# A change to a kernel

A Trainium2 kernel in raw Bass. Each change is traced through the code before it is run; then its result is given, and at the end why.

## The inputs

From the reference program:

~~~python
kernel_name = 'mk_flamingo_gated_d4_seqx_r8_309f21'
~~~

The reference program's inputs, by name, type and shape:

~~~text
x: float32 [2, 512, 128]
ctx_1024: float32 [2, 77, 128]
mask_Bx1xSxS2_if1: int32 [2, 1, 512, 77]
g_xattn: float32 [4]
g_ffn: float32 [4]
L0_xattn_w_sim: float32 [384]
L0_xattn_b_sim: float32 [1]
L0_xattn_W_qv: float32 [512, 128]
L0_xattn_b_qv: float32 [128]
L0_ffn_w1_shared: float32 [128, 512]
L0_ffn_w2_shared: float32 [512, 128]
L0_ffn_w1_routed: float32 [8, 128, 512]
L0_ffn_w2_routed: float32 [8, 512, 128]
L0_ffn_w_router: float32 [128, 8]
L1_xattn_Wq: float32 [128, 1024]
L1_xattn_Wk: float32 [128, 1024]
L1_xattn_Wv: float32 [128, 1024]
L1_xattn_Wo: float32 [1024, 128]
L1_ffn_w1: float32 [512, 128]
L1_ffn_b1: float32 [512]
L1_ffn_w2: float32 [128, 512]
L1_ffn_b2: float32 [128]
L2_xattn_Wq: float32 [128, 128]
L2_xattn_Wk: float32 [128, 128]
L2_xattn_Wv: float32 [128, 128]
L2_xattn_Wo: float32 [128, 128]
L2_xattn_bo: float32 [128]
L2_ffn_w_gate: float32 [512, 128]
L2_ffn_w_up: float32 [512, 128]
L2_ffn_w_down: float32 [128, 512]
L3_xattn_Wq: float32 [128, 128]
L3_xattn_bq: float32 [128]
L3_xattn_Wk: float32 [128, 128]
L3_xattn_bk: float32 [128]
L3_xattn_Wv: float32 [128, 128]
L3_xattn_bv: float32 [128]
L3_ffn_Wr: float32 [128, 8]
L3_ffn_br: float32 [8]
L3_ffn_W1: float32 [8, 128, 512]
L3_ffn_b1: float32 [8, 512]
L3_ffn_W2: float32 [8, 512, 128]
L3_ffn_b2: float32 [8, 128]
~~~

## The kernel

This version passes the check below. Parts that the changes do not touch are left out, as marked.

~~~python
from contextlib import ExitStack
import numpy as np
import concourse.bass as bass
from concourse import mybir
ALU = mybir.AluOpType
ACT = mybir.ActivationFunctionType
F32 = mybir.dt.float32
BF16 = mybir.dt.bfloat16
I32 = mybir.dt.int32
U32 = mybir.dt.uint32
AX = mybir.AxisListType.X
RMAX = bass.bass_isa.ReduceOp.max
RADD = bass.bass_isa.ReduceOp.add
P = 128
B, SEQ, D = 2, 512, 128
TB = SEQ // P
T = B * TB
R = 77
E = 8
FF = 512
C = FF // P
H = 16
HR = H * R
CH = -(-HR // P)
HB = 512 // R
HEADS = [(h, min(h + HB, H)) for h in range(0, H, HB)]
DH1, DH2 = 64, D // H
NK1 = H * DH1 // P
HALVES = [(h0, h1) for half in (0, H // 2) for h0, h1 in ((half, half + HB), (half + HB, half + H // 2))]
TCH = [(c, min(c + 4, CH)) for c in range(0, CH, 4)]
EPS = 1e-5
MAGIC = 1.5 * 2.0 ** 23
MASKED = -(2.0 ** 100)
GUESS = 1593268703.0
QP = 127.0
LAYERS = ["L0x", "L0f", "L1x", "L1f", "L2x", "L2f", "L3x", "L3f"]
class Ring:
    def __init__(self, banks, full, free, keys):
        self.banks, self.full_sems, self.free_sems = banks, full, free
        self.use = {k: (i % len(banks), i // len(banks)) for i, k in enumerate(keys)}
        assert len(self.use) == len(keys)
    def bank(self, key):
        return self.banks[self.use[key][0]]
    def full(self, key):
        return self.full_sems[self.use[key][0]]
# ... lines 46 to 48 left out
        return self.use[key][1] > 0
    def freed_before(self, key):
        return self.free(key), self.use[key][1]
    def filled(self, key):
        return self.full(key), self.use[key][1] + 1
    def freed(self, key):
# ... lines 55 to 75 stand in the diff
            o.append(("y0", b, e))
    for layer in ("L1x", "L2x"):
        t += [("lnT", layer, b) for b in range(B)]
        if layer == "L2x":
            s += [("q2", b) for b in range(B)]
        s += [(layer, n, i) for n in range(T) for i in range(len(HEADS))]
        for n in range(T):
            t += [("pT", layer, n, i) for i in range(len(TCH))]
# ... lines 84 to 87 left out
        if layer == "L1x":
# ... lines 89 to 95 left out
    t += [("lnT", "L3x", b) for b in range(B)]
# ... lines 97 to 99 left out
    t += [("lnT", "L3f", b) for b in range(B)]
# ... lines 101 to 105 left out
def program(nc, a, out):
    ctx = ExitStack()
    with ctx:
# ... lines 109 to 113 left out
        ctx_rows = sb("ctx_rows", [R, B, D])
# ... lines 115 to 118 left out
        wqv0 = sb("wqv0", [P, 4, D])
        row_bqv0 = sb("row_bqv0", [1, D])
        row_bo2 = sb("row_bo2", [1, D])
        row_bv3 = sb("row_bv3", [1, D])
        w_router = sb("w_router", [P, E])
        experts = sb("experts", [P, E + 1, 2, FF])
        wqT1 = sb("wqT1", [P, H * DH1 // P, D])
        wkv1 = sb("wkv1", [P, 2, H * DH1])
        wo1 = sb("wo1", [P, H * DH1 // P, D])
# ... lines 128 to 139 left out
        ident = sb("ident", [P, P])
        identb = sb("identb", [P, P], BF16)
        ones = sb("ones", [P, P])
        iota8 = sb("iota8", [P, E])
        headmask = sb("headmask", [P, H])
        inv_seq = sb("inv_seq", [P, 1])
        G = sb("G", [P, 8])
        m0 = sb("m0", [P, B, R])
        cb0 = sb("cb0_row", [1, B * R])
        m1 = sb("m1", [P, B, HR])
        n1 = sb("n1", [P, B, CH, D])
        kv2T = sb("kv2T", [P, 2, B * R])
        k2blk = sb("k2blk", [P, B, H, R])
        v2 = sb("v2", [P, B, CH, D])
        k3T = sb("k3T", [P, B * R])
        m3 = sb("m3", [P, B * R])
        cb3 = sb("cb3_row", [1, B * R])
        v3 = sb("v3", [R, B, D])
        penalty = sb("penalty", [P, T, R], BF16)
# ... lines 159 to 169 left out
        ln = sb("ln", [P, T, D])
        lnT = sb("lnT", [P, T, P])
        lnTf = lnT[:, :, :].rearrange("p t n -> p (t n)")
        att = sb("att", [P, B, TB, R])
        attT = sb("attT", [R, B, TB * P])
        amax = sb("amax", [P, B, TB])
        asum = sb("asum", [P, B, TB])
        hqT = sb("hqT", [P, B, TB * P])
        prodT = sb("prodT", [P, B, TB * P])
        bat = sb("bat", [P, B, 12])
        wb0 = sb("wb0", [P, B, D])
# ... lines 181 to 184 left out
        tw = sb("tw", [P, B, 4, TB])
# ... lines 186 to 189 left out
        pr = sb("pr", [P, 3, HR])
# ... lines 191 to 212 left out
        mask = att[:, :, :, :].rearrange("p b t r -> p (b t) r").bitcast(I32)
# ... lines 214 to 224 left out
        banks = [ctx.enter_context(nc.psum_tensor(f"bank{i}", [P, 512], F32)) for i in range(8)]
# ... lines 226 to 229 left out
        S = ring("S", banks[0:4], s_keys)
        TR = ring("T", banks[4:6], t_keys)
        O = ring("O", banks[6:8], o_keys)
# ... lines 233 to 235 left out
        def loaded(name):
            return ld_sem[name], 16 * DMAS[name]
        const_ready = sem("const_ready")
# ... lines 239 to 241 left out
        m0_ready = sem("m0_ready")
        v2T_ready = sem("v2T_ready")
        pen_ready = sem("pen_ready")
# ... lines 245 to 249 left out
        att_exp = sem("att_exp")
        att_ready = sem("att_ready")
        bmax_ready = sem("bmax_ready")
        bmax_all = sem("bmax_all")
        bat_sub = sem("bat_sub")
        bat_exp = sem("bat_exp")
        prod_ready = sem("prod_ready")
        wb0_ready = sem("wb0_ready")
        gap_ready = sem("gap_ready")
        gap_exp = sem("gap_exp")
# ... lines 260 to 275 left out
        def lnT_done(layer, b):
            return TR.freed(("lnT", layer, b))
        def pT_read(layer, n):
            if n % TB == TB - 1:
                return O.filled((layer, n // TB))
# ... lines 281 to 284 left out
        def _(sp):
            def ld(name, dst, src):
                sp.dma_start(dst, src).then_inc(ld_sem[name], 16)
            xr = a["x"].rearrange("b (t p) d -> p (b t) d", p=P)
            ld("x0", x[:, 0:TB, :], xr[:, 0:TB, :])
            ld("ctx", ctxT[:, :, :], a["ctxT"])
            ld("ctx", simw[:, :], a["simw"])
            ld("x1", x[:, TB:T, :], xr[:, TB:T, :])
# ... lines 293 to 305 stand in the diff
            ld("l3x", b3x[:, :], a["b3x"])
            ld("l3x", row_bv3[:, :], a["bv3"])
            for k in range(E + 1):
                ld(f"expert{k}", experts[:, k, 0, :], a["w1_0"][:, k, :])
                ld(f"expert{k}", experts[:, k, 1, :], a["w2_0"][:, k, :])
            ld("l1f", fw1[:, :], a["fw1"])
            ld("l1f", fw2[:, :, :], a["fw2"])
            ld("l1f", fb1[:, :], a["fb1"])
            ld("l1f", b2_1[:, :], a["b2_1"].partition_broadcast(P))
            ld("l2f", fw_gu[:, :, :], a["fw_gu"])
            ld("l2f", fw_d[:, :, :], a["fw_d"])
            ld("l3f", wr3[:, :], a["wr3"])
            ld("l3f", br3[:, :], a["br3"])
            ld("l3f", b1_3[:, :, :], a["b1_3"])
            sp.wait_ge(*O.filled(("y0", B - 1, E)))
            ld("l3f", experts[:, 0:E, 0, :], a["w1_3"])
            ld("l3f", experts[:, 0:E, 1, :], a["w2_3"])
            sp.wait_ge(*O.filled(("L1x", B - 1)))
            ld("l3f", b2_flat, a["b2_3"])
# ... lines 325 to 330 left out
        def _(pool):
            pool.dma_start(gates[:, 0:4], a["g_xattn"].partition_broadcast(P)).then_inc(ld_sem["gates"], 16)
            pool.dma_start(gates[:, 4:8], a["g_ffn"].partition_broadcast(P)).then_inc(ld_sem["gates"], 16)
            pool.memset(ident[:, :], 0.0).then_inc(pool_step, 1)
            pool.memset(headmask[:, :], 1.0).then_inc(pool_step, 1)
            pool.memset(ones[:, :], 1.0)
            pool.memset(inv_seq[:, :], 1.0 / SEQ)
            pool.iota(iota8[:, :], pattern=[[1, E]], base=0, channel_multiplier=0,
                      allow_small_or_imprecise_dtypes=True).then_inc(const_ready, 1)
            pool.wait_ge(pool_step, 2)
            pool.affine_select(out=ident[:, :], in_=ident[:, :], compare_op=ALU.not_equal, fill=1.0,
                               base=0, pattern=[[-1, P]], channel_multiplier=1).then_inc(const_ready, 1)
            pool.affine_select(out=headmask[:, :], in_=headmask[:, :], compare_op=ALU.is_ge, fill=0.0,
                               base=0, pattern=[[-DH2, H]], channel_multiplier=1).then_inc(pool_step, 1)
            pool.wait_ge(pool_step, 3)
            pool.affine_select(out=headmask[:, :], in_=headmask[:, :], compare_op=ALU.is_ge, fill=0.0,
                               base=DH2 - 1, pattern=[[DH2, H]], channel_multiplier=-1).then_inc(const_ready, 1)
            pool.wait_ge(const_ready, 2)
            pool.tensor_copy(identb[:, :], ident[:, :]).then_inc(const_ready, 1)
            for b in range(B):
                pool.wait_ge(bmax_ready, b + 1)
                pool.partition_all_reduce(bat[:, b, 1:2], bat[:, b, 0:1], P, RMAX).then_inc(bmax_all, 1)
# ... lines 353 to 355 left out
            def normalise(layer):
                for n in range(T):
                    pool.wait_ge(p_recip, T * (layer == "L2x") + n + 1)
                    v = pr[:, n % 3, :].rearrange("p (h r) -> p h r", h=H)
                    pool.tensor_tensor(v, v, psums[:, n % 3, 1, :].unsqueeze(2).to_broadcast([P, H, R]),
                                       ALU.mult).then_inc(p_ready, 1)
            normalise("L1x")
# ... lines 363 to 368 left out
        def _(act):
            def copy_out(ring_, key, dst, src):
                act.wait_ge(*ring_.filled(key))
                act.activation(dst, src, ACT.Copy).then_inc(ring_.free(key), 1)
            def copy_chunks(key, dst, c0, c1):
                bank = TR.bank(key)
                act.wait_ge(*TR.filled(key))
                full = min(c1, HR // P)
                ins = act.activation(dst[:, c0:full, :],
                                     bank[:, 0:(full - c0) * P].rearrange("p (c k) -> p c k", k=P), ACT.Copy)
                if full < c1:
                    ins = act.activation(dst[0:HR - full * P, full, :],
                                         bank[0:HR - full * P, (full - c0) * P:(full - c0 + 1) * P], ACT.Copy)
                ins.then_inc(TR.free(key), 1)
            def transposed(layer, b):
                copy_out(TR, ("lnT", layer, b), lnTf[:, b * SEQ:b * SEQ + SEQ], TR.bank(("lnT", layer, b))[:, :])
            def quantised(layer, b):
                copy_out(TR, ("xqT", layer, b), xqT[:, b * SEQ:b * SEQ + SEQ],
# ... lines 387 to 392 stand in the diff
                    copy_out(S, ("kv1", w, i), kv1T[:, w, 3 * i:3 * i + n, :],
                             S.bank(("kv1", w, i))[:, 0:n * B * R].rearrange("p (c r) -> p c r", c=n))
# ... lines 395 to 400 stand in the diff
                for i, (h0, h1) in enumerate(HALVES):
# ... lines 402 to 407 stand in the diff
            act.activation(k3T[:, :], S.bank("k3")[:, 0:B * R], ACT.Identity, bias=b3x[:, 1:2]).then_inc(S.free("k3"), 1)
            act.wait_ge(*S.filled("m3"))
            act.activation(cb3[:, :], S.bank("m3")[0:1, B * R:2 * B * R], ACT.Copy)
# ... lines 411 to 436 stand in the diff
                        key = ("h0", b, k, c)
                        act.wait_ge(*S.filled(key))
# ... lines 439 to 444 stand in the diff
                base = T * (layer == "L2x")
                def exps(n):
                    act.wait_ge(*S.freed((layer, n, len(HEADS) - 1)))
                    act.activation(pr[:, n % 3, :], pr[:, n % 3, :], ACT.Exp, scale=scale).then_inc(p_exp, 1)
                if layer == "L2x":
                    for b in range(B):
                        copy_out(S, ("q2", b), q2T[:, b, :], S.bank(("q2", b))[:, :])
                exps(0)
                for n in range(T):
# ... lines 454 to 457 left out
                    for i, (c0, c1) in enumerate(TCH):
                        copy_chunks(("pT", layer, n, i), prT[:, n % 2, :, :], c0, c1)
                    if layer == "L2x" and n == TB:
                        copy_out(O, ("L2x", 0), o2T[:, 0, :], O.bank(("L2x", 0))[:, :])
                if layer == "L2x":
                    copy_out(O, ("L2x", 1), o2T[:, 1, :], O.bank(("L2x", 1))[:, :])
            transposed("L1x", 1)
            attention("L1x", DH1 ** -0.5)
# ... lines 466 to 468 left out
            for b in range(B):
                for c in range(C):
                    key = ("h1", b, c)
                    act.wait_ge(*S.filled(key))
# ... lines 473 to 479 left out
            for n in range(T + 1):
                if n < T:
                    act.wait_ge(tscale_ready, n // TB + 1)
                    if n >= 2:
                        act.wait_ge(*S.freed(("up", n - 2)))
                    act.wait_ge(*S.filled(("gate", n)))
                    act.activation(silu[:, n % 2, :], S.bank(("gate", n))[:, :], ACT.Silu,
                                   scale=tsc[:, 2, n:n + 1]).then_inc(S.free(("gate", n)), 1)
                if n >= 1:
                    m = n - 1
                    copy_out(TR, ("guT", m), guT[:, m, :, :],
                             TR.bank(("guT", m))[:, :].bitcast(BF16)[:, 0:FF].rearrange("p (c k) -> p c k", c=C))
            for b in range(B):
                transposed("L3x", b)
            for b in range(B):
                act.wait_ge(*S.freed(("s3", b)))
                act.activation(att[:, b, :, :], att[:, b, :, :], ACT.Exp, scale=D ** -0.5).then_inc(att_exp, 1)
            for b in range(B):
                copy_out(TR, ("aT3", b), attT[:, b, :], TR.bank(("aT3", b))[0:R, :])
            for b in range(B):
                transposed("L3f", b)
            for b in range(B):
                act.wait_ge(pick_ready, b + 1)
                for c in range(C):
                    key = ("h3", b, c)
                    act.wait_ge(*S.filled(key))
# ... lines 506 to 508 left out
        def _(pe):
            def acquire(ring_, key):
                if ring_.reused(key):
                    pe.wait_ge(*ring_.freed_before(key))
                return ring_.bank(key)
            def transpose_rows(layer, b):
                key = ("lnT", layer, b)
                bank = acquire(TR, key)
                pe.wait_ge(*ln_done(layer, b))
                for t in range(TB):
                    ins = pe.transpose(bank[:, t * P:t * P + P], ln[:, b * TB + t, :], ident[:, :])
                ins.then_inc(TR.full(key), 1)
            def transpose_quantised(layer, b):
                key = ("xqT", layer, b)
                bank = acquire(TR, key)[:, :].bitcast(BF16)
# ... lines 524 to 526 left out
                ins.then_inc(TR.full(key), 1)
            def transpose_chunks(key, src, c0, c1, id_):
                bank = acquire(TR, key)
                for c in range(c0, c1):
                    n = min(P, HR - c * P)
                    ins = pe.transpose(bank[0:n, (c - c0) * P:(c - c0 + 1) * P], src[:, c * P:c * P + n], id_[:, :])
                ins.then_inc(TR.full(key), 1)
# ... lines 534 to 539 stand in the diff
                    bank = acquire(S, ("kv1", w, i))
                    for c in range(3 * i, min(3 * i + 3, NK1)):
                        ins = pe.matmul(bank[:, (c - 3 * i) * B * R:(c - 3 * i + 1) * B * R],
                                        wkv1[:, w, c * P:c * P + P], ctxTf, start=True, stop=True)
                    ins.then_inc(S.full(("kv1", w, i)), 1)
            def per_head(name, b, w, weight):
                for i, (h0, h1) in enumerate(HALVES):
                    key = (name, b, i)
                    bank = acquire(S, key)
                    pe.wait_ge(*S.freed(("kv1", w, 2)))
                    for h in range(h0, h1):
                        p0, c = DH1 * (h // NK1), h % NK1
                        ins = pe.matmul(bank[:, (h - h0) * R:(h - h0 + 1) * R], weight[p0:p0 + DH1, c, :],
                                        kv1T[p0:p0 + DH1, w, c, b * R:b * R + R], start=True, stop=True)
# ... lines 554 to 565 stand in the diff
            pe.matmul(bank[:, B * R:2 * B * R], w2x[:, 2, :], ctxTf, start=True, stop=True).then_inc(S.full("kv2"), 1)
            pe.wait_ge(*loaded("l3x"))
            bank = acquire(S, "k3")
            pe.matmul(bank[:, 0:B * R], w3x[:, 1, :], ctxTf, start=True, stop=True).then_inc(S.full("k3"), 1)
            bank = acquire(S, "m3")
            pe.wait_ge(*S.freed("k3"))
            pe.matmul(bank[:, 0:B * R], w3x[:, 0, :], k3T[:, :], start=True, stop=True)
            pe.matmul(bank[0:1, B * R:2 * B * R], b3x[:, 0:1], k3T[:, :], start=True, stop=True).then_inc(S.full("m3"), 1)
            bank = acquire(S, "v3")
            for b in range(B):
# ... lines 576 to 636 stand in the diff
                    pe.matmul(bank[:, :], experts[:, k, 0, c * P:c * P + P], lnTf[:, b * SEQ:b * SEQ + SEQ],
                              start=True, stop=True).then_inc(S.full(("h0", b, k, c)), 1)
            def expert_down(b, k):
                bank = acquire(O, ("y0", b, k))
                pe.wait_ge(*S.freed(("h0", b, k, C - 1)))
                for t in range(TB):
                    for c in range(C):
                        ins = pe.matmul(bank[:, t * D:t * D + D], hT[:, (b * (E + 1) + k) % 2, c, t * P:t * P + P],
                                        experts[:, k, 1, c * P:c * P + P], start=(c == 0), stop=(c == C - 1))
                ins.then_inc(O.full(("y0", b, k)), 1)
            order = [(b, k) for b in range(B) for k in range(E + 1)]
            for i, (b, k) in enumerate(order):
                if b == 0:
                    pe.wait_ge(*loaded(f"expert{k}"))
# ... lines 651 to 656 stand in the diff
            def attention(layer):
                def scores(n):
                    for i, (h0, h1) in enumerate(HEADS):
                        key = (layer, n, i)
                        bank = acquire(S, key)
                        o = bank[:, 0:(h1 - h0) * R]
                        if layer == "L1x":
                            ins = pe.matmul(o, lnT[:, n, :], m1[:, n // TB, h0 * R:h1 * R], start=True, stop=True)
                        else:
                            pe.matmul(o, q2T[:, n // TB, n % TB * P:(n % TB + 1) * P],
                                      k2blk[:, n // TB, h0:h1, :], start=True, stop=False)
                            ins = pe.matmul(o.rearrange("p (h r) -> p h r", h=h1 - h0), identb[:, :],
                                            penalty[:, n, :].unsqueeze(1).to_broadcast([P, h1 - h0, R]),
                                            start=False, stop=True)
                        ins.then_inc(S.full(key), 1)
                def weighted(n):
                    key = (layer, n // TB)
                    bank = acquire(O, key) if n % TB == 0 else O.bank(key)
                    o = bank[:, n % TB * P:(n % TB + 1) * P]
                    pe.wait_ge(*TR.freed(("pT", layer, n, len(TCH) - 1)))
                    for c in range(CH):
                        k = min(P, HR - c * P)
                        w, v = prT[0:k, n % 2, c, :], (n1 if layer == "L1x" else v2)[0:k, n // TB, c, :]
                        l, r = (w, v) if layer == "L1x" else (v, w)
                        ins = pe.matmul(o, l, r, start=(c == 0), stop=(c == CH - 1))
                    ins.then_inc(O.full(key) if n % TB == TB - 1 else pT_used, 1)
                def project(b):
                    bank = acquire(O, ("o2", b))
                    pe.wait_ge(*O.freed(("L2x", b)))
                    for t in range(TB):
                        o = bank[:, t * D:t * D + D]
                        pe.matmul(o, o2T[:, b, t * P:t * P + P], w2x[:, 3, :], start=True, stop=False)
                        ins = pe.matmul(o, ones[0:1, :], row_bo2[:, :], start=False, stop=True)
                    ins.then_inc(O.full(("o2", b)), 1)
                if layer == "L2x":
                    for b in range(B):
                        bank = acquire(S, ("q2", b))
                        pe.wait_ge(*lnT_done("L2x", b))
                        pe.matmul(bank[:, :], w2x[:, 0, :], lnTf[:, b * SEQ:b * SEQ + SEQ],
                                  start=True, stop=True).then_inc(S.full(("q2", b)), 1)
                    pe.wait_ge(pen_ready, 1)
                    pe.wait_ge(*S.freed(("q2", 1)))
                else:
                    for b in range(B):
                        pe.wait_ge(*lnT_done("L1x", b))
                scores(0)
                scores(1)
                for n in range(T):
# ... lines 705 to 711 left out
                    for i, (c0, c1) in enumerate(TCH):
                        transpose_chunks(("pT", layer, n, i), pr[:, n % 3, :], c0, c1, ident)
# ... lines 714 to 721 left out
            for b in range(B):
                pe.wait_ge(*TR.freed(("xqT", "L1f", b)))
# ... lines 724 to 741 left out
            for n in range(T + 2):
                if n < T:
                    if n % TB == 0:
                        pe.wait_ge(*TR.freed(("xqT", "L2f", n // TB)))
# ... lines 746 to 749 left out
                if 1 <= n <= T:
# ... lines 751 to 755 left out
                    ins.then_inc(TR.full(("guT", m)), 1)
                if n >= 2:
# ... lines 758 to 760 left out
                    pe.wait_ge(*TR.freed(("guT", m)))
# ... lines 762 to 768 left out
            for b in range(B):
                bank = acquire(S, ("s3", b))
                pe.wait_ge(*lnT_done("L3x", b))
# ... lines 772 to 776 left out
            for b in range(B):
                bank = acquire(TR, ("aT3", b))
                pe.wait_ge(att_ready, B + b + 1)
                for t in range(TB):
                    ins = pe.transpose(bank[0:R, t * P:t * P + P], att[:, b, t, :], ident[:, :])
                ins.then_inc(TR.full(("aT3", b)), 1)
            for b in range(B):
                bank = acquire(O, ("L3x", b))
                pe.wait_ge(*TR.freed(("aT3", b)))
# ... lines 786 to 791 left out
            pe.wait_ge(*loaded("l3f"))
# ... lines 793 to 798 left out
            for b in range(B):
                bank = acquire(S, ("pick", b))
                pe.wait_ge(*S.freed(("mean", b)))
                pe.matmul(bank[0:1, 0:E], mean3[:, b:b + 1], wr3[:, :], start=True, stop=True).then_inc(S.full(("pick", b)), 1)
            for b in range(B):
                pe.wait_ge(pick_ready, b + 1)
                for c in range(C):
                    bank = acquire(S, ("h3", b, c))
                    pe.wait_ge(*lnT_done("L3f", b))
                    pe.matmul(bank[:, :], w1s[:, b, c * P:c * P + P], lnTf[:, b * SEQ:b * SEQ + SEQ],
                              start=True, stop=True).then_inc(S.full(("h3", b, c)), 1)
            for b in range(B):
                bank = acquire(O, ("L3f", b))
                pe.wait_ge(*S.freed(("h3", b, C - 1)))
                for t in range(TB):
# ... lines 814 to 817 left out
                    ins = pe.matmul(o, ones[0:1, :], b2s[:, b, :], start=False, stop=True)
                ins.then_inc(O.full(("L3f", b)), 1)
        @block.vector
        def _(dve):
# ... lines 822 to 826 left out
            def normalise(layer, b, ready=True):
# ... lines 828 to 841 left out
                for t in range(b * TB, b * TB + TB):
                    ins = dve.tensor_scalar(ln[:, t, :], x[:, t, :], mv[:, t, 0:1], rstd[:, t:t + 1],
                                            ALU.subtract, ALU.mult)
                ins.then_inc(ln_ready, 1)
            def update(key, b, gate, src=None):
                rows = x[:, b * TB:b * TB + TB, :]
                dve.wait_ge(*O.filled(key))
                dve.scalar_tensor_tensor(rows, O.bank(key)[:, :].rearrange("p (t d) -> p t d", t=TB),
                                         G[:, gate:gate + 1], rows, ALU.mult, ALU.add).then_inc(O.free(key), 1)
                dve.wait_ge(*O.freed(key))
            def bc(v, n):
                return v.unsqueeze(2).to_broadcast([P, v.shape[1], n])
            dve.wait_ge(*loaded("ctx"))
            dve.tensor_scalar(m0[:, :, :], ctxT[:, :, :], simw[:, 2:3], simw[:, 0:1], ALU.mult, ALU.add).then_inc(m0_ready, 1)
# ... lines 856 to 876 stand in the diff
                step(dve.tensor_reduce(amax[:, b, :], v, AX, ALU.max))
                dve.tensor_tensor(att[:, b, :, :], v, bc(amax[:, b, :], R), ALU.subtract).then_inc(S.free(bank_key), 1)
            def softmax_out(b, count):
                dve.wait_ge(att_exp, count)
                step(dve.tensor_reduce(asum[:, b, :], att[:, b, :, :], AX, ALU.add))
                step(dve.reciprocal(asum[:, b, :], asum[:, b, :]))
                dve.tensor_tensor(att[:, b, :, :], att[:, b, :, :], bc(asum[:, b, :], R), ALU.mult).then_inc(att_ready, 1)
            for b in range(B):
                softmax_in(("sim", b), b)
                dve.tensor_reduce(bat[:, b, 0:1], amax[:, b, :], AX, ALU.max).then_inc(bmax_ready, 1)
            for b in range(B):
                dve.wait_ge(bmax_all, b + 1)
                dve.tensor_scalar(bat[:, b, 8:12], amax[:, b, :], bat[:, b, 1:2], None, ALU.subtract).then_inc(bat_sub, 1)
            for b in range(B):
                softmax_out(b, b + 1)
            dve.wait_ge(*loaded("l0x"))
            for b in range(B):
                dve.wait_ge(*S.filled(("hc", b)))
                step(dve.reciprocal(bat[:, b, 3:4], S.bank(("hc", b))[:, 0:1]))
                dve.tensor_scalar(bat[:, b, 4:5], S.bank(("hc", b))[:, 1:2], bat[:, b, 3:4], None,
                                  ALU.mult).then_inc(S.free(("hc", b)), 1)
                dve.wait_ge(*S.freed(("hc", b)))
                dve.scalar_tensor_tensor(wb0[:, b, :], wqv0[:, 3, :], bat[:, b, 4:5], wqv0[:, 0, :], ALU.mult,
                                         ALU.add).then_inc(wb0_ready, 1)
            for b in range(B):
                dve.wait_ge(*S.freed(("hq", b)))
                dve.tensor_tensor(prodT[:, b, :], hqT[:, b, :], lnTf[:, b * SEQ:b * SEQ + SEQ],
                                  ALU.mult).then_inc(prod_ready, 1)
            dve.wait_ge(gates_ready, 1)
# ... lines 906 to 911 stand in the diff
                dve.tensor_copy(logits[:, b, :, :], S.bank(key)[:, 0:TB * E].rearrange("p (t e) -> p t e", t=TB)).then_inc(S.free(key), 1)
                dve.wait_ge(*S.freed(key))
                for t in range(TB):
                    ins = dve.max(top[:, b, t, :], logits[:, b, t, :])
                step(ins)
                for t in range(TB):
                    dve.max_index(topi[:, b, t, :], top[:, b, t, :], logits[:, b, t, :])
                dve.tensor_tensor(tw[:, b, 0, :], top[:, b, :, 1], top[:, b, :, 0], ALU.subtract).then_inc(gap_ready, 1)
            for b in range(B):
                step(dve.tensor_copy(topf[:, b, :, :], topi[:, b, :, :]))
                dve.wait_ge(gap_exp, b + 1)
                step(dve.tensor_scalar(tw[:, b, 2, :], tw[:, b, 1, :], 1.0, None, ALU.add))
                step(dve.reciprocal(tw[:, b, 2, :], tw[:, b, 2, :]))
                step(dve.tensor_tensor(tw[:, b, 3, :], tw[:, b, 1, :], tw[:, b, 2, :], ALU.mult))
                for t in range(TB):
                    dve.tensor_scalar(cw[:, b, t, :], iota8[:, :], topf[:, b, t, 0:1], tw[:, b, 2, t:t + 1],
                                      ALU.is_equal, ALU.mult)
                    ins = dve.tensor_scalar(cw2[:, b, t, :], iota8[:, :], topf[:, b, t, 1:2], tw[:, b, 3, t:t + 1],
                                            ALU.is_equal, ALU.mult)
                step(ins)
                step(dve.tensor_tensor(cw[:, b, :, :], cw[:, b, :, :], cw2[:, b, :, :], ALU.add))
            def weight_stats():
                dve.wait_ge(*loaded("l1f"))
                dve.wait_ge(*loaded("l2f"))
                for i, (w, op) in enumerate(((fw1[:, :], ALU.max), (flat(fw2), ALU.max), (fw_gu[:, 0, :], ALU.add),
# ... lines 937 to 939 left out
            def weight_quantise():
# ... lines 941 to 945 left out
                for i, w in enumerate((fw1[:, :], flat(fw2))):
                    ins = dve.tensor_scalar(w, w, wsc[:, 12 + i:13 + i], MAGIC, ALU.mult, ALU.add)
                ws = (fw_gu[:, 0, :], fw_gu[:, 1, :], flat(fw_d))
                for i, w in enumerate(ws):
# ... lines 950 to 958 left out
            for b in range(B):
                for k in range(E + 1):
                    key = ("y0", b, k)
                    dve.wait_ge(*O.filled(key))
                    y = O.bank(key)[:, :].rearrange("p (t d) -> p t d", t=TB)
                    if k == 0:
                        dve.tensor_copy(acc[:, b, :, :], y).then_inc(O.free(key), 1)
                    else:
                        dve.wait_ge(*O.freed(("y0", b, k - 1)))
                        for t in range(TB):
# ... lines 969 to 974 stand in the diff
                        weight_quantise()
                    if b == 1 and k == 2:
                        normalise("L1x", 0)
                dve.wait_ge(*O.freed(("y0", b, E)))
                rows = x[:, b * TB:b * TB + TB, :]
                step(dve.scalar_tensor_tensor(rows, acc[:, b, :, :], G[:, 4:5], rows, ALU.mult, ALU.add))
            normalise("L1x", 1)
            def attention(layer, finish):
                base = T * (layer == "L2x")
                def less_max(n):
                    if n >= 3:
                        dve.wait_ge(*TR.filled(("pT", layer, n - 3, len(TCH) - 1)))
                    for i, (h0, h1) in enumerate(HEADS):
                        key = (layer, n, i)
                        v = S.bank(key)[:, 0:(h1 - h0) * R].rearrange("p (h r) -> p h r", h=h1 - h0)
                        dve.wait_ge(*S.filled(key))
# ... lines 991 to 996 stand in the diff
                        less_max(n + 1)
                    dve.wait_ge(p_exp, base + n + 1)
                    step(dve.tensor_reduce(psums[:, n % 3, 0, :], pr[:, n % 3, :].rearrange("p (h r) -> p h r", h=H),
                                           AX, ALU.add))
                    dve.reciprocal(psums[:, n % 3, 1, :], psums[:, n % 3, 0, :]).then_inc(p_recip, 1)
# ... lines 1002 to 1004 left out
            def finish_l1x(b):
                update(("L1x", b), b, 1)
                normalise("L1f", b)
                dve.wait_ge(*ln_done("L1f", b))
                step(dve.tensor_reduce(hmax[:, 2 * b:2 * b + 1], ln[:, b * TB:b * TB + TB, :].rearrange("p t d -> p (t d)"),
                                       AX, ALU.max, apply_absolute_value=True))
            attention("L1x", finish_l1x)
# ... lines 1012 to 1015 left out
            for b in range(B):
                rows = ln[:, b * TB:b * TB + TB, :]
# ... lines 1018 to 1022 left out
            for b in range(B):
                for c in range(C):
                    dve.wait_ge(*S.freed(("h1", b, c)))
# ... lines 1026 to 1037 left out
            for b in range(B):
                key = ("L1f", b)
                q, rows = qtmp[:, b, :, :], x[:, b * TB:b * TB + TB, :]
                dve.wait_ge(*O.filled(key))
                dve.tensor_tensor(q, O.bank(key)[:, :].rearrange("p (t d) -> p t d", t=TB),
                                  b2_1[:, :].unsqueeze(1).to_broadcast([P, TB, D]), ALU.add).then_inc(O.free(key), 1)
                dve.wait_ge(*O.freed(key))
                step(dve.scalar_tensor_tensor(rows, q, wsc[:, 11:12], rows, ALU.mult, ALU.add))
                normalise("L2x", b)
            def finish_l2x(b):
# ... lines 1048 to 1051 left out
                step(dve.tensor_reduce(tsc[:, 0, ts], ln[:, ts, :], AX, ALU.max, apply_absolute_value=True))
# ... lines 1053 to 1067 left out
            for n in range(T):
                if n >= 2:
                    dve.wait_ge(*TR.filled(("guT", n - 2)))
                dve.wait_ge(*S.filled(("up", n)))
                dve.wait_ge(*S.freed(("gate", n)))
# ... lines 1073 to 1075 left out
                dve.wait_ge(*S.freed(("up", n)))
# ... lines 1077 to 1082 left out
            for b in range(B):
                key = ("L2f", b)
                dve.wait_ge(*O.filled(key))
# ... lines 1086 to 1088 left out
                dve.wait_ge(*O.freed(key))
# ... lines 1090 to 1097 left out
            for b in range(B):
                dve.wait_ge(*S.filled(("mean", b)))
                dve.tensor_copy(mean3[:, b:b + 1], S.bank(("mean", b))[:, 0:1]).then_inc(S.free(("mean", b)), 1)
            dve.wait_ge(*loaded("l3f"))
            for b in range(B):
                key = ("pick", b)
                dve.wait_ge(*S.filled(key))
                dve.tensor_tensor(sc3[:, b, :], S.bank(key)[0:1, 0:E], br3[:, :], ALU.add).then_inc(S.free(key), 1)
                dve.wait_ge(*S.freed(key))
# ... lines 1107 to 1113 left out
            for b in range(B):
                rows, key = x[:, b * TB:b * TB + TB, :], ("L3f", b)
                dve.wait_ge(*O.filled(key))
# ... lines 1117 to 1159 left out
~~~

## The check

Each version is built for the chip and then run in the instruction-level simulator with its race detector on. The run must end, and the outputs must be finite and agree with the reference within bounds. A version can fail by a data race, a semaphore race, a deadlock, NaN or inf, wrong values, a read of memory that it has not written, or a refusal by the build. The simulator fills memory that was never written with NaN and refuses most reads of bytes that still belong to an earlier tile. The race detector takes semaphore waits and drains, with what follows from them, as order. Queue order serves between TensorE's matmuls and transposes, except in the row-tile case below; on another engine it does not order a compute instruction's write after an earlier compute instruction's read, whatever the distance. It also counts as data races, when nothing orders them, two engines on one PSUM bank and 32-partition quadrant, reads included; two matmuls from different row tiles of one tiling mode into one bank and quadrant; and two Pool instructions in which different Q7 cores both read or both write the same 16 partitions, the cores being counted from each operand's start partition. A wait on an engine's compute instruction covers its earlier compute instructions. Most reads of SBUF or PSUM bytes last written under another tensor's name are refused, padding included.

## Change 1, to the kernel above

~~~diff
--- before.py
+++ after.py
@@ -55,21 +55,21 @@
         return self.free(key), self.use[key][1] + 1
 def bank_keys():
     s = ["cb0"]
+    o = []
+    t = [("lnT", "L0x", b) for b in range(B)]
+    s += [("sim", b) for b in range(B)]
     s += [("kv1", w, i) for w in range(2) for i in range(3)]
     s += [("m1", b, i) for b in range(B) for i in range(len(HALVES))]
-    s += [("n1T", b, i) for b in range(B) for i in range(len(HALVES))]
-    s += ["kv2", "k3", "m3", "v3"]
-    t = [("n1", b, i) for b in range(B) for i in range(len(TCH))]
-    t += [("v2", b, i) for b in range(B) for i in range(len(TCH))]
-    o = []
-    t += [("lnT", "L0x", b) for b in range(B)]
-    s += [("sim", b) for b in range(B)]
     s += [("hc", b) for b in range(B)]
     t += [("aT0", b) for b in range(B)]
     s += [("hq", b) for b in range(B)]
     o += [("L0x", b) for b in range(B)]
+    s += [("n1T", b, i) for b in range(B) for i in range(len(HALVES))]
+    t += [("n1", b, i) for b in range(B) for i in range(len(TCH))]
     t += [("lnT", "L0f", b) for b in range(B)]
     s += [("router", b) for b in range(B)]
+    s += ["kv2", "k3", "m3", "v3"]
+    t += [("v2", b, i) for b in range(B) for i in range(len(TCH))]
     for b in range(B):
         for e in range(E + 1):
             s += [("h0", b, e, c) for c in range(C)]
@@ -293,13 +293,13 @@
             ld("mask", mask[:, :, :], a["mask"].rearrange("b (t p) r -> p (b t) r", p=P))
             ld("ctx", ctx_rows[:, :, :], a["ctx_rows"])
             ld("ctx", b_sim[:, :], a["b_sim"])
+            ld("l0x", wqv0[:, :, :], a["wqv0"])
+            ld("l0x", row_bqv0[:, :], a["bqv0"])
+            ld("l0x", w_router[:, :], a["w_router"])
             ld("l1x", wkv1[:, 0, :], a["wk1"])
             ld("l1x", wkv1[:, 1, :], a["wv1"])
             ld("l1x", wqT1[:, :, :], a["wqT1"])
             ld("l1x", wo1[:, :, :], a["wo1"])
-            ld("l0x", wqv0[:, :, :], a["wqv0"])
-            ld("l0x", row_bqv0[:, :], a["bqv0"])
-            ld("l0x", w_router[:, :], a["w_router"])
             ld("l2x", w2x[:, :, :], a["w2x"])
             ld("l2x", row_bo2[:, :], a["bo2"])
             ld("l3x", w3x[:, :, :], a["w3x"])
@@ -387,6 +387,14 @@
                          TR.bank(("xqT", layer, b))[:, :].bitcast(BF16)[:, 0:SEQ])
             act.wait_ge(*loaded("gates"))
             act.activation(G[:, :], gates[:, :], ACT.Tanh).then_inc(gates_ready, 1)
+            for b in range(B):
+                transposed("L0x", b)
+            for b in range(B):
+                act.wait_ge(*S.freed(("sim", b)))
+                act.activation(att[:, b, :, :], att[:, b, :, :], ACT.Exp).then_inc(att_exp, 1)
+                act.wait_ge(bat_sub, b + 1)
+                act.activation(bat[:, b, 8:12], bat[:, b, 8:12], ACT.Exp,
+                               accum_out=bat[:, b, 2:3]).then_inc(bat_exp, 1)
             for w in range(2):
                 for i in range(3):
                     n = min(3, NK1 - 3 * i)
@@ -395,6 +403,10 @@
             for b in range(B):
                 for i, (h0, h1) in enumerate(HALVES):
                     copy_out(S, ("m1", b, i), m1[:, b, h0 * R:h1 * R], S.bank(("m1", b, i))[:, 0:(h1 - h0) * R])
+            for b in range(B):
+                copy_out(TR, ("aT0", b), attT[:, b, :], TR.bank(("aT0", b))[0:R, :])
+            for b in range(B):
+                copy_out(S, ("hq", b), hqT[:, b, :], S.bank(("hq", b))[:, :])
             for b in range(B):
                 if b:
                     act.wait_ge(*TR.filled(("n1", b - 1, len(TCH) - 1)))
@@ -402,6 +414,11 @@
                     copy_out(S, ("n1T", b, i), nT[:, h0 * R:h1 * R], S.bank(("n1T", b, i))[:, 0:(h1 - h0) * R])
                 for i, (c0, c1) in enumerate(TCH):
                     copy_chunks(("n1", b, i), n1[:, b, :, :], c0, c1)
+            for b in range(B):
+                transposed("L0f", b)
+            for b in range(B):
+                act.wait_ge(gap_ready, b + 1)
+                act.activation(tw[:, b, 1, :], tw[:, b, 0, :], ACT.Exp).then_inc(gap_exp, 1)
             copy_out(S, "kv2", kv2T[:, :, :], S.bank("kv2")[:, 0:2 * B * R].rearrange("p (w r) -> p w r", w=2))
             act.wait_ge(*loaded("l3x"))
             act.wait_ge(*S.filled("k3"))
@@ -411,26 +428,6 @@
             act.activation(m3[:, :], S.bank("m3")[:, 0:B * R], ACT.Copy).then_inc(S.free("m3"), 1)
             copy_out(S, "v3", v3[:, :, :], S.bank("v3")[0:R, 0:B * D].rearrange("r (b d) -> r b d", b=B))
             for b in range(B):
-                for i, (c0, c1) in enumerate(TCH):
-                    copy_chunks(("v2", b, i), v2[:, b, :, :], c0, c1)
-            for b in range(B):
-                transposed("L0x", b)
-            for b in range(B):
-                act.wait_ge(*S.freed(("sim", b)))
-                act.activation(att[:, b, :, :], att[:, b, :, :], ACT.Exp).then_inc(att_exp, 1)
-                act.wait_ge(bat_sub, b + 1)
-                act.activation(bat[:, b, 8:12], bat[:, b, 8:12], ACT.Exp,
-                               accum_out=bat[:, b, 2:3]).then_inc(bat_exp, 1)
-            for b in range(B):
-                copy_out(TR, ("aT0", b), attT[:, b, :], TR.bank(("aT0", b))[0:R, :])
-            for b in range(B):
-                copy_out(S, ("hq", b), hqT[:, b, :], S.bank(("hq", b))[:, :])
-            for b in range(B):
-                transposed("L0f", b)
-            for b in range(B):
-                act.wait_ge(gap_ready, b + 1)
-                act.activation(tw[:, b, 1, :], tw[:, b, 0, :], ACT.Exp).then_inc(gap_exp, 1)
-            for b in range(B):
                 for k in range(E + 1):
                     n = b * (E + 1) + k
                     for c in range(C):
@@ -439,6 +436,10 @@
                         if n >= 2 and c == 0:
                             act.wait_ge(*O.filled(("y0", (n - 2) // (E + 1), (n - 2) % (E + 1))))
                         act.activation(hT[:, n % 2, c, :], S.bank(key)[:, :], ACT.Silu).then_inc(S.free(key), 1)
+                    if b == 0 and k == 7:
+                        for bb in range(B):
+                            for j, (c0, c1) in enumerate(TCH):
+                                copy_chunks(("v2", bb, j), v2[:, bb, :, :], c0, c1)
                     if b == B - 1 and k == 4:
                         transposed("L1x", 0)
             def attention(layer, scale):
@@ -534,6 +535,19 @@
             pe.wait_ge(*loaded("ctx"))
             bank = acquire(S, "cb0")
             pe.matmul(bank[0:1, 0:B * R], simw[:, 1:2], ctxTf, start=True, stop=True).then_inc(S.full("cb0"), 1)
+            pe.wait_ge(const_ready, 4)
+            for b in range(B):
+                transpose_rows("L0x", b)
+            pe.wait_ge(m0_ready, 1)
+            pe.wait_ge(*S.freed("cb0"))
+            for b in range(B):
+                bank = acquire(S, ("sim", b))
+                pe.wait_ge(*lnT_done("L0x", b))
+                for t in range(TB):
+                    o = bank[:, t * R:t * R + R]
+                    pe.matmul(o, lnT[:, b * TB + t, :], m0[:, b, :], start=True, stop=False)
+                    ins = pe.matmul(o, ones[0:1, :], cb0[:, b * R:b * R + R], start=False, stop=True)
+                ins.then_inc(S.full(("sim", b)), 1)
             pe.wait_ge(*loaded("l1x"))
             for w in range(2):
                 for i in range(3):
@@ -554,12 +568,50 @@
                     ins.then_inc(S.full(key), 1)
             for b in range(B):
                 per_head("m1", b, 0, wqT1)
-            pe.wait_ge(const_ready, 4)
+            for b in range(B):
+                bank = acquire(S, ("hc", b))
+                pe.wait_ge(bat_exp, b + 1)
+                pe.matmul(bank[:, 0:1], ones[:, :], bat[:, b, 2:3], start=True, stop=True)
+                for t in range(TB):
+                    ins = pe.matmul(bank[:, 1:2], ln[:, b * TB + t, :], bat[:, b, 8 + t:9 + t],
+                                    start=(t == 0), stop=(t == TB - 1))
+                ins.then_inc(S.full(("hc", b)), 1)
+            for b in range(B):
+                bank = acquire(TR, ("aT0", b))
+                pe.wait_ge(att_ready, b + 1)
+                for t in range(TB):
+                    ins = pe.transpose(bank[0:R, t * P:t * P + P], att[:, b, t, :], ident[:, :])
+                ins.then_inc(TR.full(("aT0", b)), 1)
+            for b in range(B):
+                bank = acquire(S, ("hq", b))
+                pe.wait_ge(*TR.freed(("aT0", b)))
+                pe.matmul(bank[:, :], ctx_rows[:, b, :], attT[:, b, :], start=True, stop=True).then_inc(S.full(("hq", b)), 1)
+            pe.wait_ge(*loaded("l0x"))
+            for b in range(B):
+                bank = acquire(O, ("L0x", b))
+                pe.wait_ge(wb0_ready, b + 1)
+                pe.wait_ge(*S.freed(("hq", b)))
+                pe.wait_ge(prod_ready, b + 1)
+                for t in range(TB):
+                    o = bank[:, t * D:t * D + D]
+                    pe.matmul(o, lnT[:, b * TB + t, :], wb0[:, b, :], start=True, stop=False)
+                    pe.matmul(o, hqT[:, b, t * P:t * P + P], wqv0[:, 1, :], start=False, stop=False)
+                    pe.matmul(o, prodT[:, b, t * P:t * P + P], wqv0[:, 2, :], start=False, stop=False)
+                    ins = pe.matmul(o, ones[0:1, :], row_bqv0[:, :], start=False, stop=True)
+                ins.then_inc(O.full(("L0x", b)), 1)
             for b in range(B):
                 per_head("n1T", b, 1, wo1)
                 pe.wait_ge(*S.freed(("n1T", b, len(HALVES) - 1)))
                 for i, (c0, c1) in enumerate(TCH):
                     transpose_chunks(("n1", b, i), nT, c0, c1, ident)
+            for b in range(B):
+                transpose_rows("L0f", b)
+            for b in range(B):
+                bank = acquire(S, ("router", b))
+                pe.wait_ge(*lnT_done("L0f", b))
+                for t in range(TB):
+                    ins = pe.matmul(bank[:, t * E:t * E + E], lnT[:, b * TB + t, :], w_router[:, :], start=True, stop=True)
+                ins.then_inc(S.full(("router", b)), 1)
             pe.wait_ge(*loaded("l2x"))
             bank = acquire(S, "kv2")
             pe.matmul(bank[:, 0:B * R], w2x[:, 1, :], ctxTf, start=True, stop=True)
@@ -576,61 +628,6 @@
                 pe.matmul(bank[0:R, b * D:b * D + D], ctxT[:, b, :], w3x[:, 2, :], start=True, stop=False)
                 ins = pe.matmul(bank[0:R, b * D:b * D + D], ones[0:1, 0:R], row_bv3[:, :], start=False, stop=True)
             ins.then_inc(S.full("v3"), 1)
-            for b in range(B):
-                pe.wait_ge(v2T_ready, b + 1)
-                for i, (c0, c1) in enumerate(TCH):
-                    transpose_chunks(("v2", b, i), pr[:, b, :], c0, c1, ident)
-            for b in range(B):
-                transpose_rows("L0x", b)
-            pe.wait_ge(m0_ready, 1)
-            pe.wait_ge(*S.freed("cb0"))
-            for b in range(B):
-                bank = acquire(S, ("sim", b))
-                pe.wait_ge(*lnT_done("L0x", b))
-                for t in range(TB):
-                    o = bank[:, t * R:t * R + R]
-                    pe.matmul(o, lnT[:, b * TB + t, :], m0[:, b, :], start=True, stop=False)
-                    ins = pe.matmul(o, ones[0:1, :], cb0[:, b * R:b * R + R], start=False, stop=True)
-                ins.then_inc(S.full(("sim", b)), 1)
-            for b in range(B):
-                bank = acquire(S, ("hc", b))
-                pe.wait_ge(bat_exp, b + 1)
-                pe.matmul(bank[:, 0:1], ones[:, :], bat[:, b, 2:3], start=True, stop=True)
-                for t in range(TB):
-                    ins = pe.matmul(bank[:, 1:2], ln[:, b * TB + t, :], bat[:, b, 8 + t:9 + t],
-                                    start=(t == 0), stop=(t == TB - 1))
-                ins.then_inc(S.full(("hc", b)), 1)
-            for b in range(B):
-                bank = acquire(TR, ("aT0", b))
-                pe.wait_ge(att_ready, b + 1)
-                for t in range(TB):
-                    ins = pe.transpose(bank[0:R, t * P:t * P + P], att[:, b, t, :], ident[:, :])
-                ins.then_inc(TR.full(("aT0", b)), 1)
-            for b in range(B):
-                bank = acquire(S, ("hq", b))
-                pe.wait_ge(*TR.freed(("aT0", b)))
-                pe.matmul(bank[:, :], ctx_rows[:, b, :], attT[:, b, :], start=True, stop=True).then_inc(S.full(("hq", b)), 1)
-            pe.wait_ge(*loaded("l0x"))
-            for b in range(B):
-                bank = acquire(O, ("L0x", b))
-                pe.wait_ge(wb0_ready, b + 1)
-                pe.wait_ge(*S.freed(("hq", b)))
-                pe.wait_ge(prod_ready, b + 1)
-                for t in range(TB):
-                    o = bank[:, t * D:t * D + D]
-                    pe.matmul(o, lnT[:, b * TB + t, :], wb0[:, b, :], start=True, stop=False)
-                    pe.matmul(o, hqT[:, b, t * P:t * P + P], wqv0[:, 1, :], start=False, stop=False)
-                    pe.matmul(o, prodT[:, b, t * P:t * P + P], wqv0[:, 2, :], start=False, stop=False)
-                    ins = pe.matmul(o, ones[0:1, :], row_bqv0[:, :], start=False, stop=True)
-                ins.then_inc(O.full(("L0x", b)), 1)
-            for b in range(B):
-                transpose_rows("L0f", b)
-            for b in range(B):
-                bank = acquire(S, ("router", b))
-                pe.wait_ge(*lnT_done("L0f", b))
-                for t in range(TB):
-                    ins = pe.matmul(bank[:, t * E:t * E + E], lnT[:, b * TB + t, :], w_router[:, :], start=True, stop=True)
-                ins.then_inc(S.full(("router", b)), 1)
             def expert_up(b, k):
                 for c in range(C):
                     bank = acquire(S, ("h0", b, k, c))
@@ -651,6 +648,11 @@
                 expert_up(b, k)
                 if i >= 1:
                     expert_down(*order[i - 1])
+                if b == 0 and k == 7:
+                    for bb in range(B):
+                        pe.wait_ge(v2T_ready, bb + 1)
+                        for j, (c0, c1) in enumerate(TCH):
+                            transpose_chunks(("v2", bb, j), pr[:, bb, :], c0, c1, ident)
                 if b == B - 1 and k == 4:
                     transpose_rows("L1x", 0)
             expert_down(*order[-1])
@@ -856,21 +858,22 @@
             dve.wait_ge(*S.filled("cb0"))
             dve.tensor_scalar(cb0[:, :], S.bank("cb0")[0:1, 0:B * R], b_sim[:, 0:1], None, ALU.add).then_inc(S.free("cb0"), 1)
             dve.wait_ge(*S.freed("cb0"))
-            dve.wait_ge(*loaded("mask"))
-            dve.tensor_scalar(penalty[:, :, :], mask[:, :, :], 0.0, MASKED, ALU.is_equal, ALU.mult).then_inc(pen_ready, 1)
             dve.wait_ge(*loaded("x0"))
             normalise("L0x", 0)
             dve.wait_ge(*loaded("x1"))
             normalise("L0x", 1)
-            dve.wait_ge(*S.freed("kv2"))
-            dve.wait_ge(const_ready, 4)
-            for b in range(B):
-                m = headmask[:, :].unsqueeze(2).to_broadcast([P, H, R])
-                def blocks(w):
-                    return kv2T[:, w, b * R:b * R + R].unsqueeze(1).to_broadcast([P, H, R])
-                dve.tensor_tensor(k2blk[:, b, :, :], blocks(0), m, ALU.mult)
-                dve.tensor_tensor(pr[:, b, :].rearrange("p (h r) -> p h r", h=H), blocks(1), m,
-                                  ALU.mult).then_inc(v2T_ready, 1)
+            dve.wait_ge(*loaded("mask"))
+            dve.tensor_scalar(penalty[:, :, :], mask[:, :, :], 0.0, MASKED, ALU.is_equal, ALU.mult).then_inc(pen_ready, 1)
+            def head_blocks():
+                dve.wait_ge(*S.freed("kv2"))
+                dve.wait_ge(const_ready, 4)
+                for b in range(B):
+                    m = headmask[:, :].unsqueeze(2).to_broadcast([P, H, R])
+                    def blocks(w):
+                        return kv2T[:, w, b * R:b * R + R].unsqueeze(1).to_broadcast([P, H, R])
+                    dve.tensor_tensor(k2blk[:, b, :, :], blocks(0), m, ALU.mult)
+                    dve.tensor_tensor(pr[:, b, :].rearrange("p (h r) -> p h r", h=H), blocks(1), m,
+                                      ALU.mult).then_inc(v2T_ready, 1)
             def softmax_in(bank_key, b):
                 v = S.bank(bank_key)[:, 0:TB * R].rearrange("p (t r) -> p t r", t=TB)
                 dve.wait_ge(*S.filled(bank_key))
@@ -906,6 +909,7 @@
             for b in range(B):
                 update(("L0x", b), b, 0)
                 normalise("L0f", b)
+            dve.wait_ge(const_ready, 4)
             for b in range(B):
                 key = ("router", b)
                 dve.wait_ge(*S.filled(key))
@@ -969,6 +973,8 @@
                             ins = dve.scalar_tensor_tensor(acc[:, b, t, :], y[:, t, :], cw[:, b, t, k - 1:k],
                                                            acc[:, b, t, :], ALU.mult, ALU.add)
                         ins.then_inc(O.free(key), 1)
+                    if b == 0 and k == 2:
+                        head_blocks()
                     if b == 0 and k == 3:
                         weight_stats()
                     if b == 0 and k == 5:
@@ -991,6 +997,8 @@
                         step(dve.tensor_reduce(pmax[:, n % 3, h0:h1], v, AX, ALU.max))
                         dve.tensor_tensor(pr[:, n % 3, h0 * R:h1 * R].rearrange("p (h r) -> p h r", h=h1 - h0), v,
                                           bc(pmax[:, n % 3, h0:h1], R), ALU.subtract).then_inc(S.free(key), 1)
+                if layer == "L1x":
+                    dve.wait_ge(*TR.filled(("v2", B - 1, len(TCH) - 1)))
                 less_max(0)
                 for n in range(T):
                     if n + 1 < T:
~~~

### Trace

1. Inventory of the diff.
 - `bank_keys`: S, T and O key order; S has 4 banks, T 2, O 2.
 - SP loads: the three `l0x` DMAs move ahead of `l1x`.
 - ACT: L0x copies and exps move ahead of kv1; aT0/hq go after m1; L0f and the gap exp go after n1; v2 copies go into the expert loop at b=0, k=7.
 - PE: the same moves, and `const_ready` 4 is awaited earlier.
 - DVE: penalty moves after normalise L0x; the k2blk/pr products become `head_blocks()`, called at b=0, k=2; a `const_ready` wait is added before the router; a `TR.filled(v2 last)` wait is added before L1x `less_max(0)`.

2. Ring order, S. H=16, R=77, HR=1232, CH=10, HB=6, HALVES = (0,6),(6,8),(8,14),(14,16), TCH has 3 entries. S indices: cb0 0; sim 1,2; kv1 3-8; m1 9-16; hc 17,18; hq 19,20; n1T 21-28; router 29,30; kv2 31, k3 32, m3 33, v3 34; h0 from 35. PE issues cb0, sim, kv1, m1, hc, hq, n1T, router, kv2, k3, m3, v3, experts. The orders agree, and the total before h0 is 35 as it was.

3. Ring order, T: lnT L0x 0,1; aT0 2,3; n1 4-9; lnT L0f 10,11; v2 12-17; lnT L1x 18,19. PE issues v2 at i=7 and `transpose_rows("L1x", 0)` at b=1, k=4 (i=13), so v2 comes first. ACT also copies v2 at k=7 before L1x at k=4 of b=1. O is unchanged: L0x, then y0.

4. Can PE and ACT block in the early phase? PE: lnT L0x needs `ln_done`, from DVE normalise. DVE by then needs only cb0 and x. ACT copies lnT, then waits for `S.freed(sim)`. DVE frees sim after normalise and the mask load. ACT's `bat_sub` wait needs DVE after Pool's `bmax_all`, which needs `bmax_ready`. DVE issues both `bat_sub` instructions before `softmax_out`, so ACT's alternation of exp(att) and exp(bat) closes. Meanwhile kv1(0,2), index 5 in bank 1, needs sim 0 freed by DVE. Nothing points back.

5. Middle phase. ACT copies kv1 and m1 (PE's `per_head` waits on `S.freed(("kv1", w, 2))`, index 5 gives value 2). PE hc, index 17 in bank 1, needs m1 index 13 freed by ACT; DVE then makes wb0. PE aT0 waits `att_ready`, which DVE raised before its hc wait; ACT copies aT0, PE does hq, ACT copies hq, DVE makes prodT, PE does L0x. DVE updates and normalises L0f while PE does n1T and n1. For n1, ACT copies nT for b=0, then three chunks over two T banks, and before b=1 waits for the last n1 fill of b=0. The order matches PE's, so no cycle.

6. Late phase. Router banks 1 and 2 (indices 29, 30) are freed by DVE before its `gap_exp` wait. m3 (33) and v3 (34) need exactly those. ACT performs the gap exp before kv2; it needs only DVE's `gap_ready`. kv2 is index 31, bank 3, `freed` value 8.

7. Does v2 inside the experts deadlock? At i=7 PE issues `expert_up(0,7)`, `expert_down(0,6)`, then waits `v2T_ready`. DVE raises it at k=2, after y0(0,2) is filled (PE i=3) and kv2 is freed (before ACT's first expert). ACT at k=7, n=7 waits for y0(0,5), filled at i=6, finishes its four Silus, then drains v2. `expert_down(0,6)` needs hT of k=6 and an O bank freed by DVE. DVE at k=3 does weight work on its own loads. All waits point backwards.

8. Mask shares att: `mask = att[...].bitcast(I32)`. DVE's penalty read now precedes att writes by less. Queue order is not enough for write after read. `softmax_in` first does `step(dve.tensor_reduce(amax...))`, and only then writes att. Is step a wait on that instruction? Its body is left out, but the passing code leans on it for amax feeding the very next subtract, so it must order. A wait on the reduce covers the earlier penalty. Closed, and both names are tensor att.

9. WAR on ln and lnT. normalise L0f rewrites ln, which hc matmuls read: `update` waits `O.filled(("L0x", b))`, a later PE instruction. ACT's L0f copy rewrites lnT, read by PE's L0x matmuls and DVE's prodT. ACT waits for the fill of lnT L0f; PE issued it after L0x, which waited `prod_ready`. Covered for b=0 and b=1.

10. pr. head_blocks writes pr[:,0] and pr[:,1] at k=2. If nT is a view of pr (that line is left out), its n1 transposes precede the kv2 matmul on PE, ACT's copy follows, and DVE waits `S.freed("kv2")`. After it, PE reads pr for v2 while L1x `less_max` overwrites slots 0 and 1. The new wait on `TR.filled(("v2", 1, 2))`, index 17, bank 1, value 9, covers all six transpose groups. The earlier head_blocks writes are also ordered through `v2T_ready`.

11. Does any reader lose a wait? iota8 is read by the top-2 code, formerly after head_blocks' `const_ready` 4; the added wait before the router replaces it. headmask keeps its own wait. k2blk is read by PE in L2x, and PE's `v2T_ready` waits of 1 and 2 cover both k2blk writes, each preceding its increment. ident and ones on PE are behind the earlier `const_ready` 4. v2 is read in L2x `weighted`, after pT frees by ACT, later than the v2 copies. m0 and cb0 keep their waits.

12. Banks and semaphores. Row tiles at 0 and 64 in `per_head` stay in separate keys, and bank reuse requires the former key freed, so no two row tiles meet in a bank. Free semaphores are raised by both ACT and DVE on one bank (sim 0 by DVE, then kv1(0,2) by ACT), but PE's acquire orders the second behind the first, so value 1 can come only from the DVE. Load order changes no totals.

13. kv1T and nT allocations are left out. Their writes now fall after the start of L0x work instead of before. The printed L0x buffers have their own `sb` names, and printed lines show no overlap; nothing is charged to this.

14. Forecast: the riskiest new access is `less_max` overwriting pr slots still read by the v2 transposes, closed by `dve.wait_ge(*TR.filled(("v2", B - 1, len(TCH) - 1)))`. Next is penalty against att, closed by the stepped reduce. No fault follows from the printed lines, and a pass is expected.

Verdict before the run: it passes the check (chance of passing: 88 in 100).

### Result

The version passed the check.

## Why change 1 passed

A near version deadlocked:

~~~text
DeadlockException: Deadlock detected!
simulate(): machine quiescent with 34 timeline(s) still parked — deadlock:
  core 0 I-1267: parked on SemWait { wait: SyncWait { sync_type: semaphore, id: 107, ant_name: Some("S3_free"), wait_mode: sem_ge_imm, wait_value: Some(17), wait_reg: None }, receive_overhead_ns: 29 }
  core 0 I-134: parked on SemWait { wait: SyncWait { sync_type: semaphore, id: 160, ant_name: Some("p_recip"), wait_mode: sem_ge_imm, wait_value: Some(1), wait_reg: None }, receive_overhead_ns: 35 }
[cut]
~~~

From that version to this one:

~~~diff
--- before.py
+++ after.py
@@ -438,7 +438,7 @@
                         act.activation(hT[:, n % 2, c, :], S.bank(key)[:, :], ACT.Silu).then_inc(S.free(key), 1)
                     if b == 0 and k == 7:
-                        for b in range(B):
-                            for i, (c0, c1) in enumerate(TCH):
-                                copy_chunks(("v2", b, i), v2[:, b, :, :], c0, c1)
+                        for bb in range(B):
+                            for j, (c0, c1) in enumerate(TCH):
+                                copy_chunks(("v2", bb, j), v2[:, bb, :, :], c0, c1)
                     if b == B - 1 and k == 4:
                         transposed("L1x", 0)
@@ -652,6 +652,6 @@
                     for bb in range(B):
                         pe.wait_ge(v2T_ready, bb + 1)
-                        for i, (c0, c1) in enumerate(TCH):
-                            transpose_chunks(("v2", bb, i), pr[:, bb, :], c0, c1, ident)
+                        for j, (c0, c1) in enumerate(TCH):
+                            transpose_chunks(("v2", bb, j), pr[:, bb, :], c0, c1, ident)
                 if b == B - 1 and k == 4:
                     transpose_rows("L1x", 0)
~~~

The easiest place to break was the v2 copy nested in ACT's expert loop. There `n = b * (E + 1) + k` and `key = ("h0", b, k, c)` are formed from the outer `b`. `for bb in range(B):` leaves `b` at 0 for k=8; `j` replaces `i`.

In the near version the inner loop reused `b`, so Python left it at 1 after k=7. ACT at k=8 then took n=17 and waited for ("h0", 1, 8, 0), skipping ("h0", 0, 8, c).

The message fits. By the code's ring, h0 starts at index 35, so ("h0", 0, 8, 0) is index 67, bank 3, use 16. The next tenant is index 71, ("h0", 1, 0, 0), use 17, and its `acquire` needs S3_free at 17. I-1267 parked there is likely that acquire. PE cannot fill batch 1 until ACT frees batch 0's last expert. The `p_recip` wait is likely Pool's first, downstream.

The deciding rule is Python's loop-name scope in the builder code, with `freed_before` giving the use count.

The other moves hold. Ring order matches issue order, and `dve.wait_ge(*TR.filled(("v2", B - 1, len(TCH) - 1)))` keeps `less_max` off pr until the v2 transposes have read it. On DVE, `head_blocks` is a function, so its `b` is local.

On a chip. No chip run of this version is shown, and a pass in the simulator leaves that open.

The trace in hindsight. The forecast was right. Steps 2, 3 and 7 decided it: ring order agrees, and at k=7 every wait points backwards. Step 10 correctly closed the pr reuse.

Step 4 is false in "DVE by then needs only cb0 and x": `dve.wait_ge(*loaded("ctx"))` stands first too, an input load, so no cycle follows.

Step 7 followed k=7 but not k=8, and never tested whether the nested loop changes `b`, the one risk the near run exposes. It holds here through `bb`.

Step 8 rested on the unprinted body of `step`, and step 13 left kv1T and nT open. The pass shows no fault there in the simulator.

To carry over. When a loop is moved inside another loop of a Python-built kernel, check that its variables do not rebind names the outer body uses later, and trace the trip after the inserted block against the ring's use counts.
